# A change to a kernel

A Trainium2 kernel in raw Bass for eight cores. Each change is traced through the code before it is run; then its result is given, and at the end why.

## The inputs

The reference program's inputs, by name, type and shape, before any split over the cores:

~~~text
x: float32 [8, 256, 128]
ctx_512: float32 [8, 1601, 64]
L0_xattn_Wq: float32 [128, 128]
L0_xattn_bq: float32 [128]
L0_xattn_Wk: float32 [64, 128]
L0_xattn_bk: float32 [128]
L0_xattn_Wv: float32 [64, 128]
L0_xattn_bv: float32 [128]
L0_xattn_Wo: float32 [128, 128]
L0_xattn_bo: float32 [128]
L0_ffn_gamma1: float32 [128]
L0_ffn_Wq: float32 [128, 128]
L0_ffn_bq: float32 [128]
L0_ffn_Wdown: float32 [128, 64]
L0_ffn_bdown: float32 [64]
L0_ffn_Wup: float32 [64, 256]
L0_ffn_bup: float32 [256]
L0_ffn_Wo: float32 [128, 128]
L0_ffn_bo: float32 [128]
L0_ffn_gamma2: float32 [128]
L0_ffn_Wg: float32 [128, 8]
L0_ffn_bg: float32 [8]
L0_ffn_We: float32 [8, 128, 128]
L1_xattn_Wq: float32 [128, 1024]
L1_xattn_Wk: float32 [64, 1024]
L1_xattn_Wv: float32 [64, 1024]
L1_xattn_Wo: float32 [1024, 128]
L1_xattn_bo: float32 [128]
L1_ffn_w1: float32 [512, 128]
L1_ffn_conv_w: float32 [512, 1, 3]
L1_ffn_conv_b: float32 [512]
L1_ffn_w2: float32 [128, 512]
L2_xattn_Wq: float32 [128, 128]
L2_xattn_bq: float32 [128]
L2_xattn_Wk: float32 [64, 128]
L2_xattn_bk: float32 [128]
L2_xattn_Wv: float32 [64, 128]
L2_xattn_bv: float32 [128]
L2_ffn_macro_w: float32 [128, 4]
L2_ffn_micro_w: float32 [4, 128, 2]
L2_ffn_gate_w: float32 [8, 128, 256]
L2_ffn_up_w: float32 [8, 128, 256]
L2_ffn_down_w: float32 [8, 256, 128]
L3_xattn_Wq: float32 [128, 128]
L3_xattn_Wkv: float32 [256, 64]
L3_xattn_Wo: float32 [128, 128]
L3_ffn_gate_w: float32 [32, 128]
L3_ffn_gate_bias: float32 [32]
L3_ffn_w_gate: float32 [32, 64, 128]
L3_ffn_w_up: float32 [32, 64, 128]
L3_ffn_w_down: float32 [32, 128, 64]
L3_ffn_sh_gate: float32 [128, 128]
L3_ffn_sh_up: float32 [128, 128]
L3_ffn_sh_down: float32 [128, 128]
~~~

## The kernel

This version passes the check below. Parts that the changes do not touch are left out, as marked.

~~~python
import math
from contextlib import ExitStack
import concourse.bass as bass
from concourse import mybir
F32 = mybir.dt.float32
F16 = mybir.dt.float16
BF16 = mybir.dt.bfloat16
ALU = mybir.AluOpType
ACT = mybir.ActivationFunctionType
AX = mybir.AxisListType
P = 128
CORES = 8
B, S, D, DC, LK = 1, 256, 128, 64, 1601
NT = B * S // P
QT = S // P
KT = -(-LK // P)
LAST = LK - (KT - 1) * P
PIECES = [(0, 401), (401, 400), (801, 400), (1201, 400)]
NP_ = len(PIECES)
CB = DC + 2
# ... lines 21 to 36 left out
def semaphores(nc, stack, name):
    taken = []
    def clear():
        first = last = None
        for k, handle in enumerate(sorted(taken, key=lambda h: h.num)):
            first = handle.num if k == 0 or handle.num != last + 1 else first
            last = handle.num
            runs[first] = last
        for first, last in runs.items():
            nc.gpsimd.sem_clear(range(first, last + 1))
        nc.all_engine_barrier()
    def sem(n):
        handle = stack.enter_context(nc.semaphore(f"{name}_{n}"))
        taken.append(handle)
        return handle
    runs = {}
    stack.callback(clear)
    return sem
class Weights:
    def __init__(self, nc, stack, name, sources, views, room):
        self.tile, self.loads, self.each, start = {}, [], {}, 0
        self.nc, self.stack, self.name, self.sources = nc, stack, name, sources
        self.arrived = stack.enter_context(nc.semaphore(f"{name}_weights"))
        for n, src in sources.items():
            shape, parts = views.get(n, (src.shape, [tuple(slice(None) for _ in src.shape)]))
            words = math.prod(shape[1:])
            tile = room[0:shape[0], start:start + words]
            self.tile[n] = tile if len(shape) == 2 else tile.rearrange("p (a b) -> p a b", a=shape[1])
            self.loads += [(self.tile[n][part], src) for part in parts]
            start += words
        self.all = 16 * len(self.loads)
    def tiles(self, *names):
        return [self.tile[n] for n in names]
    def load_each(self, sp, *names):
# ... lines 71 to 76 stand in the diff
def root_ready(nc, g):
    nc.scalar.activation(g.root[:, :], g.cols[:, 0:1], ACT.Sqrt)
def layer_norm(nc, g, name, ahead):
    with ExitStack() as c:
        sem = semaphores(nc, c, name)
        sb = lambda n, s, d=F32: c.enter_context(nc.sbuf_tensor(f"{name}_{n}", s, d))
        stats = sb("stats", [P, NT, 6])
        xn = sb("xn", [P, NT, D])
        ps = c.enter_context(nc.psum_tensor(f"{name}_ps", [P, 512], F32))
        stats_done, moments_done, std_done = sem("stats_done"), sem("moments_done"), sem("std_done")
        rstd_done, xn_done, turned, xnT_done = sem("rstd_done"), sem("xn_done"), sem("turned"), sem("xnT_done")
        block = c.enter_context(nc.Block())
        @block.sync
        def _(sp):
            if ahead:
                ahead.load(sp)
# ... lines 93 to 105 left out
        def _(act):
            act.wait_ge(moments_done, NT)
            nc.scalar.activation(g.std[:, :], g.mv[:, :, 1], ACT.Sqrt, bias=g.cols[:, 0:1]).then_inc(std_done, 1)
# ... lines 109 to 129 left out
        _, n, c, _ = self.jobs[job]
        return self.raw[job % self.RAW][0:n, 0:c.stop - c.start, :]
    def load(self, sp):
        for job, (src, _, c, _) in enumerate(self.jobs):
# ... lines 134 to 139 left out
        _, n, c, parts = self.jobs[job]
# ... lines 141 to 144 left out
        _, n, c, parts = self.jobs[job]
# ... lines 146 to 151 left out
        before = [k for k in range(job) if len(self.jobs[k][3]) == 2]
# ... lines 153 to 160 left out
def small_attention(nc, g, name, w, ahead, scale, experts, first=None):
    H, DH, HG, W = 16, 8, 4, 32
    G, HV, MROW = H // HG, DH + 1, 0
    N = HG * P
    SB, MB, PB = 2, 3, 4
    CHUNKS = [list(range(2 * c, min(2 * c + 2, KT))) for c in range(-(-KT // 2))]
    NCH = len(CHUNKS)
    SIXES = [list(range(6 * c, min(6 * c + 6, KT))) for c in range(-(-KT // 6))]
    HALVES = [(0, 801), (801, 800)]
    WIDTHS = [(0, 512), (512, 512), (1024, 512), (1536, LK - 1536)]
    TAIL = len(WIDTHS) - 1
    with ExitStack() as c:
        sem = semaphores(nc, c, name)
        sb = lambda n, s, d=F32: c.enter_context(nc.sbuf_tensor(f"{name}_{n}", s, d))
        pb = lambda n, s: c.enter_context(nc.psum_tensor(f"{name}_{n}", s, F32))
        wq, wo, bq, bo = w.tiles("wq", "wo", "bq", "bo")
        raw_a, raw_b = w.tiles("wk_a", "wv_a"), w.tiles("wk_b", "wv_b")
        wk_a, wk_b, wv_a, wv_b = sb("wk_a", [P, G, P], F16), sb("wk_b", [CB, G, P], F16), sb("wv_a", [P, H * HV], F16), sb("wv_b", [CB, H * HV], F16)
        wk_c, wv_c = sb("wk_c", [CB, G, P], F16), sb("wv_c", [CB, H * HV], F16)
        bqs, bqn = sb("bqs", [P, G]), sb("bqn", [P, G])
        ctx_a, ctx_b = g.ctx_a, g.ctx_b
        k16, v = sb("k16", [P, G, LK], F16), sb("v", [P, KT, H * HV])
        kf, kneg = sb("kf", [P, 2 * G - 2, 801]), sb("kneg", [P, 801], F16)
        stats, xn = sb("stats", [P, NT, 6]), sb("xn", [P, NT, D])
        qf, qneg, q16 = sb("qf", [P, G, S]), sb("qneg", [P, S], F16), sb("q16", [P, G, HG, S], F16)
        mx, negm = sb("mx", [P, 2, HG, len(WIDTHS)]), sb("negm", [P, 2, HG], F16)
        prob = sb("prob", [P, PB, 2 * N])
        acc = sb("acc", [P, G, S])
        rec, on, onT = sb("rec", [P, QT, H]), sb("on", [P, QT, D]), sb("onT", [P, S])
        warm = sb("warm", [P, 1])
        split = ExpertSplit(nc, g, c, sem, name, experts)
        stage = sb("stage", [P, LK]) if first else None
        ps_s, ps_m = [pb(f"ps_s{i}", [P, 2 * N]) for i in range(SB)], [pb(f"ps_m{i}", [P, 512]) for i in range(MB)]
        ps_o = pb("ps_o", [P, P])
        stats_done, moments_done, std_done = sem("stats_done"), sem("moments_done"), sem("std_done")
        rstd_done, xn_done, turned, xnT_done = sem("rstd_done"), sem("xn_done"), sem("turned"), sem("xnT_done")
        wk_cast, wv_cast, wsplit, bq_done = sem("wk_cast"), sem("wv_cast"), sem("wsplit"), sem("bq_done")
        kj, k_high, k_zero, k_out, kn, kc = sem("k_made"), sem("k_high"), sem("k_first"), sem("k_out"), sem("k_negated"), sem("k_split")
        vj, vf, qj, q_out = sem("v_made"), sem("v_out"), sem("q_made"), sem("q_out")
        zeroed, out_zeroed, qx, q_step, qb = sem("zeroed"), sem("out_zeroed"), sem("q_biased"), sem("q_step"), sem("q_blocks")
        qk, ex, pv, mm, mr, nm = sem("scores"), sem("exped"), sem("pv"), sem("maxmm"), sem("maxed"), sem("negmax")
        mj, mf, ac, rc = sem("side"), sem("side_free"), sem("acc_out"), sem("recip")
# ... lines 203 to 209 stand in the diff
                    engine.wait_ge(w.each[n], 16)
            else:
                engine.wait_ge(w.arrived, w.all)
        LEAD = 4.5
# ... lines 214 to 248 stand in the diff
        for i, op in enumerate(turns):
            op["slot"], op["prior"] = ps_s[i % SB], turns[i - SB] if i >= SB else None
        def slot_free(engine, op):
            prior = op["prior"]
            if prior and prior["kind"] == "S":
                engine.wait_ge(ex, at(prior, "ex"))
            elif prior and prior["kind"] == "K" and prior["g"] == 0:
                engine.wait_ge(k_zero, prior["half"] + 1)
            elif prior and prior["kind"] == "K":
                engine.wait_ge(k_out, 2 * prior["g"] + prior["half"] - 1)
            elif prior and prior["kind"] == "QA":
                engine.wait_ge(q_out, G - 1)
            elif prior:
                engine.wait_ge(vf, prior["six"] + 1)
        lent = [op for op in plan.steps if op["kind"] in ("M", "Q1", "Q2", "T", "W", "O")]
        for i, op in enumerate(lent):
            op["bank"], op["before"] = ps_m[i % MB], lent[i - MB] if i >= MB else None
        turn_bank = ps_m[MB - 1]
        def bank_free(engine, op):
            before = op["before"]
            if before and before["kind"] == "M":
                engine.wait_ge(mr, at(before, "mr"))
            elif before:
                engine.wait_ge(mf, at(before, "mf"))
        def height(op):
            return rows(CHUNKS[op["chunk"]][0])
        block = c.enter_context(nc.Block())
        @block.sync
        def _(sp):
            if first:
# ... lines 279 to 286 stand in the diff
            if first:
                sp.wait_ge(v_in, 16)
        @block.tensor
        def _(pe):
            pe.sem_inc(pv, PB)
            def project_keys(op):
# ... lines 293 to 299 stand in the diff
                    nc.tensor.matmul(op["slot"][:, k0:k1], wk_a[:, op["g"], :], ctx_a[:, c0 + k0:c0 + k1], start=True, stop=False)
                    r = nc.tensor.matmul(op["slot"][:, k0:k1], wk_b[:, op["g"], :], ctx_b[:, c0 + k0:c0 + k1], start=False, stop=True)
                r.then_inc(kj, 1)
            def turn():
                for t in range(NT):
                    pe.wait_ge(xn_done, t + 1)
# ... lines 306 to 317 stand in the diff
                    if op["chunk"] == 0:
                        pe.wait_ge(mf, at(op["queries"], "mf"))
                    slot_free(pe, op)
                    slot = op["slot"]
                    for i, t in enumerate(CHUNKS[op["chunk"]]):
                        n = rows(t)
                        r = nc.tensor.matmul(slot[0:n, i * N:(i + 1) * N], k16[:, op["g"], t * P:t * P + n],
                                             q16[:, op["g"], :, op["q"] * P:(op["q"] + 1) * P], start=True, stop=True)
                    r.then_inc(qk, 1)
                elif k == "PV":
                    m = op["count"]["pv"] - PB - 1
                    if op["chunk"] == 0 and op["count"]["ac"] > 0:
                        pe.wait_ge(ac, at(op, "ac"))
                    elif op["chunk"] == 0:
                        pe.wait_ge(out_zeroed, 1)
                    if op["u"] == 0 and op["chunk"] in (0, 3, 6):
                        pe.wait_ge(vf, op["chunk"] // 3 + 1)
                    pe.wait_ge(ex, at(op, "pv", PB))
                    for i, t in enumerate(CHUNKS[op["chunk"]]):
                        n = rows(t)
                        for j in range(HG):
                            h0 = (op["g"] * HG + j) * HV
                            r = nc.tensor.matmul(ps_o[W * j:W * j + HV, 0:P], v[0:n, t, h0:h0 + HV],
                                                 prob[0:n, m % PB, i * N + j * P:i * N + (j + 1) * P], start=t == 0, stop=t == KT - 1)
                    r.then_inc(pv, 1)
                elif k == "M":
# ... lines 344 to 350 left out
                            pe.wait_ge(kc, 2 * op["g"] + op["piece"] - 1)
                        else:
                            pe.wait_ge(k_zero, op["piece"] + 1)
                    bank_free(pe, op)
                    bank, (k0, n) = op["bank"], WIDTHS[op["piece"]]
                    for i in range(HG if op["piece"] == TAIL else 1):
                        r = nc.tensor.matmul(bank[:, i * n:(i + 1) * n], q16[:, op["g"], op["j"] + i, op["q"] * P:(op["q"] + 1) * P],
# ... lines 358 to 372 stand in the diff
                    for i, t in enumerate(SIXES[op["six"]]):
                        n = rows(t)
                        o = op["slot"][0:n, i // 3 * 512 + i % 3 * H * HV:i // 3 * 512 + (i % 3 + 1) * H * HV]
# ... lines 376 to 400 stand in the diff
                        weights_here(pe, "wo")
                        r = nc.tensor.matmul(op["bank"][:, 0:D], onT[:, op["q"] * P:(op["q"] + 1) * P], wo[:, :], start=True, stop=True)
                    r.then_inc(mj, 1)
            plan.run(emit)
        @block.scalar
        def _(act):
            if first:
# ... lines 408 to 426 stand in the diff
            nc.scalar.activation(bqn[:, :], bqs[:, :], ACT.Identity, scale=g.cols[:, 3:4]).then_inc(bq_done, 1)
            act.wait_ge(bq_done, 2)
            def keys_out(op):
                act.wait_ge(kj, 2 * op["g"] + op["half"] + 1)
                c0, n = HALVES[op["half"]]
                if op["g"] == 0:
# ... lines 433 to 443 stand in the diff
                    n, width = height(op), N * len(CHUNKS[op["chunk"]])
                    act.wait_ge(qk, at(op, "qk"))
                    act.wait_ge(pv, at(op, "qk"))
# ... lines 447 to 454 stand in the diff
                    n, t0, t1 = rows(tiles[-1]), tiles[0], tiles[-1] + 1
                    if len(tiles) == 1:
                        nc.scalar.activation(v[0:n, t0, :], op["slot"][0:n, 0:H * HV], ACT.Copy).then_inc(vf, 1)
                    else:
                        nc.scalar.activation(v[:, t0:t1, :].rearrange("p (b t) d -> p b (t d)", b=2),
                                             op["slot"][:, :].rearrange("p (b w) -> p b w", b=2)[:, :, 0:3 * H * HV], ACT.Copy).then_inc(vf, 1)
                elif k == "Q1":
                    act.wait_ge(mj, at(op, "mj"))
# ... lines 463 to 496 stand in the diff
            for t in range(NT):
                dve.wait_ge(stats_done, t + 1)
                nc.vector.bn_aggr(g.mv[:, t, :], stats[:, t, :]).then_inc(moments_done, 1)
            dve.wait_ge(std_done, 1)
            nc.vector.reciprocal(g.rstd[:, :], g.std[:, :]).then_inc(rstd_done, 1)
# ... lines 502 to 524 stand in the diff
                nc.vector.tensor_copy(wv_c[:, :], raw_b[1][:, :]).then_inc(wv_cast, 1)
                dve.wait_ge(wv_cast, 1)
                nc.vector.scalar_tensor_tensor(wv_b[:, :], wv_c[:, :], g.cols[0:CB, 7:8], raw_b[1][:, :], ALU.mult, ALU.add).then_inc(wsplit, 1)
            def emit(op):
                k = op["kind"]
                if k == "M":
                    dve.wait_ge(mm, at(op, "mm"))
                    if op["first"] and op["u"] >= 2:
                        dve.wait_ge(nm, op["u"] - 1)
                    bank, n = op["bank"], WIDTHS[op["piece"]][1]
                    if op["piece"] == TAIL:
                        nc.vector.reduce_max(mx[:, op["par"], :, TAIL], bank[:, 0:HG * n].rearrange("p (j n) -> p j n", n=n), AX.X).then_inc(mr, 1)
# ... lines 537 to 545 stand in the diff
                    if op["u"] >= 2:
                        dve.wait_ge(mj, at(sides["Q2", op["u"] - 2], "mj"))
                    nc.vector.tensor_reduce(negm[:, op["par"], :], mx[:, op["par"], :, :], AX.X, ALU.max, negate=True).then_inc(nm, 1)
                elif k == "B":
                    if first:
                        weights_here(dve, "bo")
                        nc.vector.tensor_tensor(g.x[:, :, :], g.x[:, :, :], bo[:, None, :].broadcast_to([P, NT, D]), ALU.add).then_inc(xn_done, 1)
                elif k == "T":
                    dve.wait_ge(mj, at(op, "mj"))
                    heads = op["bank"][:, 0:H * HV].rearrange("p (h r) -> p h r", r=HV)
                    nc.vector.reciprocal(rec[:, op["q"], :], heads[:, :, DH]).then_inc(rc, 1)
                    dve.wait_ge(rc, at(op, "rc"))
                    nc.vector.tensor_tensor(on[:, op["q"], :].rearrange("p (h d) -> p h d", d=DH), heads[:, :, 0:DH],
                                            rec[:, op["q"], :, None].broadcast_to([P, H, DH]), ALU.mult).then_inc(mf, 1)
                elif k == "O":
                    dve.wait_ge(mj, at(op, "mj"))
                    if first:
                        dve.wait_ge(xn_done, NT + 1)
                    nc.vector.tensor_tensor(g.x[:, op["q"], :], op["bank"][:, 0:D], g.x[:, op["q"], :], ALU.add).then_inc(mf, 1)
# ... lines 565 to 582 stand in the diff
                    for j in range(HG):
                        part = slice(W * j, W * j + W)
                        if j:
                            pool.wait_ge(q_step, HG * op["g"] + j)
# ... lines 587 to 592 stand in the diff
                    if i:
                        pool.wait_ge(kc, i)
                    nc.gpsimd.tensor_scalar(kneg[:, 0:n], kf[:, i, 0:n], g.cols[:, 2:3], None, ALU.mult).then_inc(kn, 1)
                    pool.wait_ge(kn, i + 1)
                    c0 = HALVES[op["half"]][0]
                    nc.gpsimd.tensor_tensor(k16[:, op["g"], c0:c0 + n], kf[:, i, 0:n], kneg[:, 0:n], ALU.add).then_inc(kc, 1)
                elif k == "E":
                    split.rest(pool, op["job"])
            plan.run(emit)
def wide_attention(nc, g, name, w, ahead, H, HG, DH, scale, combined, biased):
    G = H // HG
    C1 = DC + 1
    N = HG * S
    PAIR = 2 // HG
    PB, SB, MB = 8, 3, 3
    POOLED = 9
    SV = KT - POOLED + 1
    total = B * G
    with ExitStack() as c:
        sem = semaphores(nc, c, name)
        sb = lambda n, s, d=F32: c.enter_context(nc.sbuf_tensor(f"{name}_{n}", s, d))
        pb = lambda n, s: c.enter_context(nc.psum_tensor(f"{name}_{n}", s, F32))
        wq, wk, wv, bo = w.tiles("wq", "wk", "wv", "bo")
        wo = w.tile["wo"] if combined else None
        bq = w.tile["bq"] if biased else None
        wqk = sb("wqk", [P, H, P])
        bqk = sb("bqk", [1, P]) if biased else None
        wvo = sb("wvo", [P, G, D])
        k_a, k_b, v = g.ctx_a, g.ctx_b, g.ctx_v
        q_a, q_b = sb("q_a", [P, 4, N], F16), sb("q_b", [C1, 4, N], F16)
        mx, negm = sb("mx", [P, QT, HG, NP_]), sb("negm", [P, QT, HG], F16)
        prob = sb("prob", [P, PB, N])
        sum_p, sum_v = sb("sum_p", [P, 2, N]), sb("sum_v", [P, 2, N])
        acc, rec, on = sb("acc", [P, S]), sb("rec", [P, S]), sb("on", [P, G, S])
        warm = sb("warm", [P, 1])
        layer_norm(nc, g, name + "n", ahead)
        ps_s, ps_m = [pb(f"ps_s{i}", [P, 512]) for i in range(SB)], [pb(f"ps_m{i}", [P, 512]) for i in range(MB)]
        ps_o, ps_w = pb("ps_o", [P, 512]), pb("ps_w", [P, 512])
        qk, ex, pv, mm, mr, nm = sem("scores"), sem("exped"), sem("pv"), sem("maxmm"), sem("maxed"), sem("negmax")
        mj, mf, qc = sem("side"), sem("side_free"), sem("q_cast")
        ac, od = sem("acc_out"), sem("normed")
        sp_, sv = sem("sum_pool"), sem("sum_vector")
        LEAD = 8
        timed = []
        for s in range(total):
            base = KT * s
# ... lines 639 to 652 left out
        incs = {"S": dict(qk=1, ex=1), "PV": dict(pv=1), "M": dict(mm=1, mr=1), "MF": dict(nm=1),
# ... lines 654 to 658 left out
        def _(pe):
            pe.sem_inc(pv, PB)
            pe.wait_ge(w.arrived, w.all)
            def emit(op):
                k = op["kind"]
                if k == "S":
# ... lines 665 to 668 left out
                    bank = ps_s[(op["count"]["qk"] - 1) % SB]
# ... lines 670 to 672 left out
                elif k == "PV":
# ... lines 674 to 678 left out
                    for j in range(HG):
                        r0 = DC * (t % 2 if PAIR == 2 else j)
# ... lines 681 to 683 left out
                elif k == "M":
# ... lines 685 to 689 left out
                    r0 = DC * (op["q"] % 2)
                    nc.tensor.matmul(ps_m[(op["count"]["mm"] - 1) % MB][:, 0:n], q_a[r0:r0 + DC, op["par4"], q0:q0 + P],
                                     g.ctx_hi[r0:r0 + DC, k0:k0 + n], start=True, stop=True).then_inc(mm, 1)
                elif k in ("F", "Q1", "Q2", "N", "O"):
# ... lines 694 to 708 left out
                    elif k == "Q2":
                        pe.wait_ge(nm, at(op, "nm"))
                        for j in range(HG):
                            for q in range(QT):
                                c0 = j * S + q * P
# ... lines 714 to 718 left out
                            r = nc.tensor.matmul(ps_w[rows_ * j:rows_ * j + rows_, 0:S], g.ones[:, 0:rows_], sum_v[:, op["par"], j * S:(j + 1) * S],
                                                 start=True, stop=True)
# ... lines 721 to 797 left out
                    nc.vector.tensor_tensor(dst, dst, sum_p[:, op["par"], :], ALU.add).then_inc(sv, 1)
# ... lines 799 to 839 left out
def folded_attention(nc, g, name, w, ahead, scale):
    H, HG = 16, 2
    G = H // HG
    C1 = DC + 1
    N = HG * S
    SB, MB, PB = 2, 2, 4
    CHUNKS = [list(range(2 * c, min(2 * c + 2, KT))) for c in range(-(-KT // 2))]
    NCH = len(CHUNKS)
    SUMS = NCH
    with ExitStack() as c:
        sem = semaphores(nc, c, name)
        sb = lambda n, s, d=F32: c.enter_context(nc.sbuf_tensor(f"{name}_{n}", s, d))
        pb = lambda n, s: c.enter_context(nc.psum_tensor(f"{name}_{n}", s, F32))
        bo = w.tile["bo"]
        wqk, wvo = g.wqk, g.wvo
        stats, xn = sb("stats", [P, NT, 6]), sb("xn", [P, NT, D])
        q_a, q_b = sb("q_a", [P, 4, N], F16), sb("q_b", [C1, 4, N], F16)
        mx, negm = sb("mx", [P, QT, HG, NP_]), sb("negm", [P, QT, HG], F16)
        prob = sb("prob", [P, PB, 2 * N])
        sum_w, total = sb("sum_w", [P, 2, 2 * N]), sb("total", [P, 2, N])
        acc, rec = sb("acc", [P, 2, S]), sb("rec", [P, 2, QT, HG])
        warm = sb("warm", [P, 1])
        ps_s, ps_m = [pb(f"ps_s{i}", [P, 2 * N]) for i in range(SB)], [pb(f"ps_m{i}", [P, 512]) for i in range(MB)]
        ps_o, ps_w = pb("ps_o", [P, 512]), pb("ps_w", [P, 512])
        stats_done, moments_done, std_done = sem("stats_done"), sem("moments_done"), sem("std_done")
        rstd_done, xn_done, turned, xnT_done = sem("rstd_done"), sem("xn_done"), sem("turned"), sem("xnT_done")
        qk, ex, pv, mm, mr, nm = sem("scores"), sem("exped"), sem("pv"), sem("maxmm"), sem("maxed"), sem("negmax")
        mj, mf, qc = sem("side"), sem("side_free"), sem("q_cast")
        ac, xs, sp_ = sem("acc_out"), sem("x_added"), sem("summed")
        LEAD = 4.5
        timed = []
        for s in range(G):
            base = KT * s
# ... lines 873 to 882 left out
        incs = {"S": dict(qk=1, ex=1), "PV": dict(pv=1), "M": dict(mm=1, mr=1), "MF": dict(nm=1),
# ... lines 884 to 895 left out
        def _(pe):
            pe.sem_inc(pv, PB)
            def keep_busy():
                nc.tensor.matmul(ps_s[1][:, 0:512], g.ctx_a[:, 0:P], g.ctx_a[:, 0:512], start=True, stop=True)
# ... lines 900 to 904 left out
            def emit(op):
                k = op["kind"]
                if k == "S":
# ... lines 908 to 911 left out
                    for i, t in enumerate(CHUNKS[op["chunk"]]):
                        n, bank = rows(t), slice(i * N, (i + 1) * N)
# ... lines 914 to 937 left out
                elif k in ("Q1", "Q2", "N", "O"):
# ... lines 939 to 945 left out
                    elif k == "Q2":
                        pe.wait_ge(nm, at(op, "nm"))
                        for j in range(HG):
                            for q in range(QT):
                                c0 = j * S + q * P
# ... lines 951 to 956 left out
                                r = nc.tensor.matmul(ps_w[:, q * HG + j:q * HG + j + 1], total[:, op["par"], c0:c0 + P], g.ones[:, 0:1], start=True, stop=True)
# ... lines 958 to 960 left out
                            r = nc.tensor.matmul(ps_w[:, q * HG * D:(q + 1) * HG * D], acc[:, op["par"], q * P:(q + 1) * P],
                                                 wvo[:, op["s"], :, :].rearrange("p j d -> p (j d)"), start=True, stop=True)
# ... lines 963 to 1084 left out
        sem = semaphores(nc, c, name)
# ... lines 1086 to 1115 left out
def head_mix_ffn(nc, g, name, w, ahead, next_scale):
    H, DH, E = 16, 8, 8
    C3 = 3 * D
    with ExitStack() as c:
        sem = semaphores(nc, c, name)
        sb = lambda n, s, d=F32: c.enter_context(nc.sbuf_tensor(f"{name}_{n}", s, d))
        pb = lambda n, s, d=F32: c.enter_context(nc.psum_tensor(f"{name}_{n}", s, d))
# ... lines 1123 to 1128 left out
            wqkv, wdT, wup, wo, bdown, brow, bo, gamma = w.tiles("wq", "wdT", "wup", "wo", "bdown", "brow", "bo", "gamma1")
# ... lines 1130 to 1165 left out
                    wq, wk, wv, wo_n = ahead.tiles("wq", "wk", "wv", "wo")
# ... lines 1167 to 1410 left out
def conv_ffn(nc, g, name, w, ahead):
    F = 512
    FC = F // P
    with ExitStack() as c:
        sem = semaphores(nc, c, name)
        sb = lambda n, s, d=F32: c.enter_context(nc.sbuf_tensor(f"{name}_{n}", s, d))
        pb = lambda n, s, d=F32: c.enter_context(nc.psum_tensor(f"{name}_{n}", s, d))
# ... lines 1418 to 1522 left out
        def _(dve):
# ... lines 1524 to 1551 left out
            def emit(kind, t, b):
                if kind == "quant":
                    free(dve, s["turn"], t)
                    free1(dve, s["quant"], t)
                    N = 7
# ... lines 1557 to 1592 left out
                elif kind == "quant2":
# ... lines 1594 to 1596 left out
                    N = 5
# ... lines 1598 to 1616 left out
def expert_ffn(nc, g, name, w, ahead, NF, FE, shared, routing, beside):
# ... lines 1618 to 1625 left out
    with ExitStack() as c:
        sem = semaphores(nc, c, name)
        sb = lambda n, s, d=F32: c.enter_context(nc.sbuf_tensor(f"{name}_{n}", s, d))
        pb = lambda n, s, d=F32: c.enter_context(nc.psum_tensor(f"{name}_{n}", s, d))
# ... lines 1630 to 1638 left out
        warm = sb("warm", [P, 1])
# ... lines 1640 to 1642 left out
        logits, out, turned, sig = sem("logits"), sem("out"), sem("turned"), sem("sig")
# ... lines 1644 to 1760 left out
class PairedRouting:
    G, EPS = 4, 1e-9
    @staticmethod
    def tiles(sb, w):
        return dict(top=sb("r_top", [P, NT]), eq=sb("r_eq", [P, NT, 4]), den=sb("r_den", [P, NT]), inv=sb("r_inv", [P, NT]),
                    us=sb("r_us", [P, NT, 4]), ui=sb("r_ui", [P, NT, 4]), order=w.tile["order"], done=sb("r_done", [P, 1]))
    @staticmethod
    def route(nc, step, sg, comb, x):
        G = PairedRouting.G
        v, T = nc.vector, [P, NT, G]
# ... lines 1771 to 1786 left out
class GroupedRouting:
    G, PER, TOPG, SCALE, TAKEN = 8, 4, 4, 2.5, -3.0e38
    @staticmethod
    def tiles(sb, w):
        E = 32
        return dict(bias=w.tile["bias"], sc=sb("r_sc", [P, NT, E]), hi=sb("r_hi", [P, NT, 8, 2]), lo=sb("r_lo", [P, NT, 8, 2]),
                    a=sb("r_a", [P, NT, 8]), b=sb("r_b", [P, NT, 8]), gs=sb("r_gs", [P, NT, 8]),
                    gt=sb("r_gt", [P, NT, 8, 8]), eq=sb("r_eq", [P, NT, 8, 8]), before=w.tile["before"],
                    m8=sb("r_m8", [P, NT, 8]), left=sb("r_left", [P, NT, E]), w=sb("r_w", [P, NT, E]), sum=sb("r_sum", [P, NT]),
                    inv=sb("r_inv", [P, NT]), done=sb("r_done", [P, 1]))
    @staticmethod
    def route(nc, step, sg, comb, x):
        R, v, E = GroupedRouting, nc.vector, 32
# ... lines 1800 to 1845 left out
        g.xnT = sb("xnT", [P, B, S])
        g.mv = sb("mv", [P, NT, 2])
        g.std, g.rstd = sb("std", [P, NT]), sb("rstd", [P, NT])
        g.ident, g.ones = sb("ident", [P, P]), sb("ones", [P, P])
        g.cols = sb("cols", [P, 10])
# ... lines 1851 to 1857 left out
        g.ident16 = sb("ident16", [P, P], F16)
        g.ctx_a, g.ctx_b, g.ctx_v = sb("ctx_a", [P, LK], F16), sb("ctx_b", [CB, LK], F16), sb("ctx_v", [P, KT, DC])
        g.ctx_hi = sb("ctx_hi", [P, LK], F16)
        g.wqk, g.wvo = sb("wqk", [P, 16, 2, DC]), sb("wvo", [P, 8, 2, D])
# ... lines 1862 to 1883 left out
        for k, (_, run, _, _) in enumerate(phases):
# ... lines 1885 to 1903 left out
    part = np.arange(P)
    cols = np.zeros((P, 10), np.float32)
# ... lines 1906 to 1917 left out
        wq = np.zeros((P, 16, 32), np.float32)
# ... lines 1919 to 1995 left out
~~~

## The check

Each version is built for the chip and then run in the instruction-level simulator with its race detector on. The run must end, and the outputs must be finite and agree with the reference within bounds. A version can fail by a data race, a semaphore race, a deadlock, NaN or inf, wrong values, a read of memory that it has not written, or a refusal by the build. The simulator fills memory that was never written with NaN and refuses most reads of bytes that still belong to an earlier tile.

## Change 1, to the kernel above

~~~diff
--- before.py
+++ after.py
@@ -71,6 +71,9 @@
         for n in names:
             self.each[n] = self.stack.enter_context(self.nc.semaphore(f"{self.name}_{n}_here"))
             sp.dma_start(self.tile[n], self.sources[n]).then_inc(self.each[n], 16)
+    def load_part(self, sp, n, key, part):
+        self.each[key] = self.stack.enter_context(self.nc.semaphore(f"{self.name}_{key}_here"))
+        sp.dma_start(self.tile[n][:, part, :], self.sources[n][:, part, :]).then_inc(self.each[key], 16)
     def load(self, sp):
         for dst, src in self.loads:
             sp.dma_start(dst, src).then_inc(self.arrived, 16)
@@ -203,7 +206,7 @@
         if first:
             x_in, c_in, id_in, v_in = sem("x_in"), sem("c_in"), sem("ident_in"), sem("ctx_v_in")
             ctx_in, ctx_cast, ctx_split = [sem(f"ctx_in{h}") for h in range(2)], sem("ctx_cast"), sem("ctx_split")
-            made, ones_row = sem("made"), sem("ones_row")
+            made, ones_row, ones_made = sem("made"), sem("ones_row"), sem("ones_made")
         def weights_here(engine, *names):
             if first:
                 for n in names:
@@ -214,35 +217,40 @@
         head = -KT - LEAD
         timed = []
         timed += [(head - 3, dict(kind="Q1", g=0)), (head - 2.9, dict(kind="QD", g=0))]
+        timed += [(head - 1 if first else head - 3.1, dict(kind="K", g=0, half=0)), (head - 0.9, dict(kind="K", g=0, half=1)), (head - 0.8, dict(kind="KW"))]
         for h in range(2):
-            timed += [(head - 1 + 0.1 * h, dict(kind="K", g=0, half=h)), (head - 0.5 + 2 * h, dict(kind="K0", half=h))]
-        timed.append((head + 0.5, dict(kind="QA")))
+            timed.append((head - 0.5 + 2 * h, dict(kind="K0", half=h)))
+        timed.append((head + 3.7, dict(kind="QA")))
         for n in range(1, G):
             for h in range(2):
-                timed += [(head + 1.5 + 1.4 * (2 * (n - 1) + h), dict(kind="K", g=n, half=h)), (head + 1.6 + 1.4 * (2 * (n - 1) + h), dict(kind="KD", g=n, half=h))]
-            timed.append((head + 1.7 + 1.4 * (2 * (n - 1) + 1), dict(kind="QD", g=n)))
+                timed += [(head + 1.2 + 1.4 * (2 * (n - 1) + h), dict(kind="K", g=n, half=h)), (head + 1.3 + 1.4 * (2 * (n - 1) + h), dict(kind="KD", g=n, half=h))]
+            timed.append((head + 1.4 + 1.4 * (2 * (n - 1) + 1), dict(kind="QD", g=n)))
         for k in range(len(SIXES)):
-            timed.append((head + 9.9 + 1.4 * k, dict(kind="V", six=k)))
+            timed.append((head + 9.6 + 1.4 * k, dict(kind="V", six=k)))
         for u in range(G * QT):
             base = KT * u
             window = base + head
             f = dict(u=u, g=u // QT, q=u % QT, par=u % 2)
             q2 = dict(kind="Q2", **f)
+            last = base + 13.1
             timed += [(base - LEAD - 0.1, dict(kind="MF", **f)), (base - LEAD + 0.2, q2)]
             pieces = [(j, k) for k in range(TAIL) for j in range(HG)] + [(0, TAIL)]
             for i, (j, k) in enumerate(pieces):
                 timed.append((window + i * KT / len(pieces), dict(kind="M", j=j, piece=k, first=i == 0, **f)))
             for k in range(NCH):
                 timed += [(base + 2 * k - 2, dict(kind="S", chunk=k, queries=q2, **f)),
-                          (base + 2 * min(k | 1, NCH - 1) + 2.5 + 0.01 * (k % 2), dict(kind="PV", chunk=k, **f))]
+                          (base + (2 * (k | 1) + 2.6 if k < NCH - 3 else last + 1.5 * (k == NCH - 1 and u == G * QT - 1)), dict(kind="PV", chunk=k, **f))]
             timed.append((base + KT + 1.9, dict(kind="A", **f)))
             if f["g"] == G - 1:
-                timed += [(base + KT + 3.6, dict(kind="T", **f)), (base + KT + 6.6, dict(kind="W", **f)), (base + KT + 8.6, dict(kind="O", **f))]
+                turned_back = dict(kind="T", **f)
+                timed += [(base + KT + 3.6, turned_back), (base + KT + 6.6, dict(kind="W", **f)), (base + KT + 8.6, dict(kind="O", **f))]
+                if u == G * QT - 1:
+                    timed.append((base + KT - 1, dict(kind="TA", last=turned_back, **f)))
         timed.append((4, dict(kind="B")))
         timed += [(KT * (1.8 + 5.8 * k / len(split.jobs)), dict(kind="E", job=k)) for k in range(len(split.jobs))]
-        incs = {"S": dict(qk=1, ex=1), "PV": dict(pv=1), "M": dict(mm=1, mr=1), "MF": dict(nm=1), "K": {}, "K0": {}, "KD": {}, "V": {}, "QA": {},
+        incs = {"S": dict(qk=1, ex=1), "PV": dict(pv=1), "M": dict(mm=1, mr=1), "MF": dict(nm=1), "K": {}, "K0": {}, "KD": {}, "KW": {}, "V": {}, "QA": {},
                 "Q1": dict(mj=1, mf=1), "QD": {}, "Q2": dict(mj=1, mf=1),
-                "A": dict(ac=1), "T": dict(mj=1, mf=1, rc=1), "W": dict(mj=1, mf=1), "O": dict(mj=1, mf=1), "B": {}, "E": {}}
+                "A": dict(ac=1), "TA": {}, "T": dict(mj=1, mf=1, rc=1), "W": dict(mj=1, mf=1), "O": dict(mj=1, mf=1), "B": {}, "E": {}}
         plan = Plan(timed, incs, dict(qk=0, ex=0, pv=PB, mm=0, mr=0, nm=0, mj=0, mf=1, ac=0, rc=0))
         sides = {(op["kind"], op["u"]): op for op in plan.steps if op["kind"] == "Q2"}
         turns = [op for op in plan.steps if op["kind"] in ("S", "K", "V", "QA")]
@@ -279,8 +287,12 @@
                 sp.dma_start(g.x[:, :, :], first["x"]).then_inc(x_in, 16)
                 sp.dma_start(g.cols[:, :], first["cols"]).then_inc(c_in, 16)
                 sp.dma_start(g.ident[:, :], first["ident"]).then_inc(id_in, 16)
-                w.load_each(sp, "wk_a", "wk_b")
-                w.load_each(sp, "wq", "bq", "wv_a", "wv_b", "wo", "bo")
+                for n in ("wk_a", "wk_b", "wq"):
+                    w.load_part(sp, n, n + "0", slice(0, 1))
+                w.load_each(sp, "bq")
+                for n in ("wk_a", "wk_b", "wq"):
+                    w.load_part(sp, n, n + "1", slice(1, G))
+                w.load_each(sp, "wv_a", "wv_b", "wo", "bo")
                 sp.dma_start(g.ctx_v[:, :, :], first["ctxV"]).then_inc(v_in, 16)
             ahead.load(sp)
             split.load(sp)
@@ -293,7 +305,7 @@
                 if first and op["g"] == 0:
                     pe.wait_ge(ctx_split, op["half"] + 1)
                     pe.wait_ge(ones_row, 1)
-                pe.wait_ge(wsplit, 1)
+                pe.wait_ge(wsplit, 1 if op["g"] == 0 else 2)
                 slot_free(pe, op)
                 c0, n = HALVES[op["half"]]
                 for k0, k1 in ((0, 512), (512, n)):
@@ -306,12 +318,21 @@
                     if first and t == 0:
                         pe.wait_ge(id_in, 16)
                     nc.tensor.transpose(turn_bank[:, t * P:(t + 1) * P], xn[:, t, :], g.ident[:, :]).then_inc(turned, 1)
+            def keep_busy(times):
+                for k in range(times):
+                    nc.tensor.matmul(ps_m[1][:, 0:P], g.ones[:, :], g.ones[:, :], start=True, stop=True)
             if first:
-                turn()
-            else:
-                for op in turns[0:2]:
-                    project_keys(op)
-                turn()
+                pe.wait_ge(ones_made, 1)
+            keep_busy(8 if first else 4)
+            turn()
+            if first:
+                keep_busy(2)
+            def turn_back(op, bank, groups):
+                taken = g.ident[:, :].rearrange("p (h r) -> p h r", r=W)[:, :, 0:HV]
+                for gg in groups:
+                    r = nc.tensor.matmul(bank[:, gg * HG * HV:(gg + 1) * HG * HV].rearrange("p (h d) -> p h d", d=HV),
+                                         acc[:, gg, op["q"] * P:(op["q"] + 1) * P], taken, start=True, stop=True)
+                return r
             def emit(op):
                 k = op["kind"]
                 if k == "S":
@@ -358,15 +379,17 @@
                                              k16[:, op["g"], k0:k0 + n], start=True, stop=True)
                     r.then_inc(mm, 1)
                 elif k == "K":
-                    if first or op["g"]:
-                        project_keys(op)
+                    project_keys(op)
+                    if op["g"] == 0 and op["half"] == 1:
+                        keep_busy(2)
                 elif k == "QA":
+                    weights_here(pe, "wq1")
                     slot_free(pe, op)
                     for n in range(1, G):
                         r = nc.tensor.matmul(op["slot"][:, (n - 1) * S:n * S], wq[:, n, :], g.xnT[:, 0, :], start=True, stop=True)
                     r.then_inc(qj, 1)
                 elif k == "V":
-                    pe.wait_ge(wsplit, 2)
+                    pe.wait_ge(wsplit, 3)
                     if first:
                         pe.wait_ge(ctx_split, 2)
                     slot_free(pe, op)
@@ -376,25 +399,25 @@
                         nc.tensor.matmul(o, ctx_a[:, t * P:t * P + n], wv_a[:, :], start=True, stop=False)
                         r = nc.tensor.matmul(o, ctx_b[:, t * P:t * P + n], wv_b[:, :], start=False, stop=True)
                     r.then_inc(vj, 1)
+                elif k == "TA":
+                    bank_free(pe, op["last"])
+                    pe.wait_ge(ac, (G - 1) * QT)
+                    turn_back(op, op["last"]["bank"], range(G - 1))
                 elif k in ("Q1", "Q2", "T", "W", "O"):
                     bank_free(pe, op)
                     pe.wait_ge(mf, at(op, "mf", 1))
                     if k == "Q1":
                         if op["g"] == 0:
                             pe.wait_ge(xnT_done, 1)
-                            weights_here(pe, "wq")
+                            weights_here(pe, "wq0")
                         r = nc.tensor.matmul(op["bank"][:, 0:S], wq[:, op["g"], :], g.xnT[:, 0, :], start=True, stop=True)
                     elif k == "Q2":
                         pe.wait_ge(nm, at(op, "nm"))
                         for j in range(HG):
-                            r0 = W * j + MROW
-                            r = nc.tensor.matmul(op["bank"][r0:r0 + 1, 0:P], negm[:, op["par"], j:j + 1], g.ident16[:, :], start=True, stop=True)
+                            r = nc.tensor.matmul(op["bank"][MROW:MROW + 1, j * P:(j + 1) * P], negm[:, op["par"], j:j + 1], g.ident16[:, :], start=True, stop=True)
                     elif k == "T":
                         pe.wait_ge(ac, op["u"] + 1)
-                        taken = g.ident[:, :].rearrange("p (h r) -> p h r", r=W)[:, :, 0:HV]
-                        for gg in range(G):
-                            r = nc.tensor.matmul(op["bank"][:, gg * HG * HV:(gg + 1) * HG * HV].rearrange("p (h d) -> p h d", d=HV),
-                                                 acc[:, gg, op["q"] * P:(op["q"] + 1) * P], taken, start=True, stop=True)
+                        r = turn_back(op, op["bank"], range(G) if op["u"] < G * QT - 1 else [G - 1])
                     elif k == "W":
                         r = nc.tensor.transpose(op["bank"][:, 0:P], on[:, op["q"], :], g.ident[:, :])
                     elif k == "O":
@@ -408,19 +431,28 @@
                 for h, (c0, n) in enumerate(HALVES):
                     for part in range(2):
                         act.dma_start(stage[part * DC:(part + 1) * DC, c0:c0 + n], first["ctxT"][:, c0:c0 + n]).then_inc(ctx_in[h], 16)
+                act.wait_ge(ones_made, 1)
+                nc.scalar.activation(warm[:, :], g.ones[:, 0:1], ACT.Sqrt)
                 act.wait_ge(c_in, 16)
             act.wait_ge(moments_done, NT)
             nc.scalar.activation(g.std[:, :], g.mv[:, :, 1], ACT.Sqrt, bias=g.cols[:, 0:1]).then_inc(std_done, 1)
-            nc.scalar.activation(warm[:, :], g.cols[:, 0:1], ACT.Exp)
-            weights_here(act, "wk_a", "wk_b")
-            nc.scalar.activation(wk_a[:, :, :], raw_a[0][:, :, :], ACT.Copy)
-            nc.scalar.activation(wk_c[:, :, :], raw_b[0][:, :, :], ACT.Copy).then_inc(wk_cast, 1)
+            def keys_cast(part, *names):
+                weights_here(act, *names)
+                nc.scalar.activation(wk_a[:, part, :], raw_a[0][:, part, :], ACT.Copy)
+                nc.scalar.activation(wk_c[:, part, :], raw_b[0][:, part, :], ACT.Copy).then_inc(wk_cast, 1)
+            def context_high(h):
+                act.wait_ge(ctx_in[h], 32)
+                c0, n = HALVES[h]
+                nc.scalar.activation(g.ctx_hi[:, c0:c0 + n], stage[:, c0:c0 + n], ACT.Copy).then_inc(ctx_cast, 1)
+            keys_cast(slice(0, 1), "wk_a0", "wk_b0")
             if first:
-                act.wait_ge(turned, NT)
-                nc.scalar.activation(g.xnT[:, 0, :], turn_bank[:, 0:S], ACT.Copy).then_inc(xnT_done, 1)
-                for h, (c0, n) in enumerate(HALVES):
-                    act.wait_ge(ctx_in[h], 32)
-                    nc.scalar.activation(g.ctx_hi[:, c0:c0 + n], stage[:, c0:c0 + n], ACT.Copy).then_inc(ctx_cast, 1)
+                context_high(0)
+            else:
+                keys_cast(slice(1, G))
+            act.wait_ge(turned, NT)
+            nc.scalar.activation(g.xnT[:, 0, :], turn_bank[:, 0:S], ACT.Copy).then_inc(xnT_done, 1)
+            if first:
+                context_high(1)
             weights_here(act, "bq")
             nc.scalar.activation(bqs[:, :], bq[:, :], ACT.Copy, scale=scale).then_inc(bq_done, 1)
             act.wait_ge(bq_done, 1)
@@ -433,11 +465,6 @@
                     nc.scalar.activation(k16[:, 0, c0:c0 + n], op["slot"][:, 0:n], ACT.Copy).then_inc(k_high, 1)
                 else:
                     nc.scalar.activation(kf[:, 2 * op["g"] - 2 + op["half"], 0:n], op["slot"][:, 0:n], ACT.Copy).then_inc(k_out, 1)
-            if not first:
-                for op in turns[0:2]:
-                    keys_out(op)
-                act.wait_ge(turned, NT)
-                nc.scalar.activation(g.xnT[:, 0, :], turn_bank[:, 0:S], ACT.Copy).then_inc(xnT_done, 1)
             def emit(op):
                 k = op["kind"]
                 if k == "S":
@@ -447,8 +474,10 @@
                     m = op["count"]["qk"] - 1
                     nc.scalar.activation(prob[0:n, m % PB, 0:width], op["slot"][0:n, 0:width], ACT.Exp).then_inc(ex, 1)
                 elif k == "K":
-                    if first or op["g"]:
-                        keys_out(op)
+                    keys_out(op)
+                elif k == "KW":
+                    if first:
+                        keys_cast(slice(1, G), "wk_a1", "wk_b1")
                 elif k == "V":
                     act.wait_ge(vj, op["six"] + 1)
                     tiles = SIXES[op["six"]]
@@ -463,34 +492,33 @@
                     nc.scalar.activation(qneg[:, :], op["bank"][:, 0:S], ACT.Identity, bias=bqn[:, 0:1], scale=g.cols[:, 9:10]).then_inc(qx, 1)
                     nc.scalar.activation(qf[:, 0, :], op["bank"][:, 0:S], ACT.Identity, bias=bqs[:, 0:1], scale=g.cols[:, 1:2]).then_inc(mf, 1)
                 elif k == "QA":
+                    nc.scalar.activation(warm[:, :], g.cols[:, 0:1], ACT.Exp)
                     act.wait_ge(qj, 1)
                     for n in range(1, G):
                         nc.scalar.activation(qf[:, n, :], op["slot"][:, (n - 1) * S:n * S], ACT.Identity, bias=bqs[:, n:n + 1],
                                              scale=g.cols[:, 1:2]).then_inc(q_out, 1)
                 elif k == "Q2":
                     act.wait_ge(mj, at(op, "mj"))
-                    for j in range(HG):
-                        r0 = W * j + MROW
-                        r = nc.scalar.activation(q16[r0:r0 + 1, op["g"], j, op["q"] * P:(op["q"] + 1) * P], op["bank"][r0:r0 + 1, 0:P], ACT.Copy)
-                    r.then_inc(mf, 1)
+                    nc.scalar.activation(q16[MROW:MROW + 1, op["g"], :, op["q"] * P:(op["q"] + 1) * P],
+                                         op["bank"][MROW:MROW + 1, 0:N].rearrange("p (j q) -> p j q", j=HG), ACT.Copy).then_inc(mf, 1)
                 elif k == "E":
                     split.round(act, op["job"])
                 elif k == "A":
                     act.wait_ge(pv, at(op, "pv"))
                     nc.scalar.activation(acc[:, op["g"], op["q"] * P:(op["q"] + 1) * P], ps_o[:, 0:P], ACT.Copy).then_inc(ac, 1)
+                    if op["u"] == G * QT - 1:
+                        root_ready(nc, g)
                 elif k == "W":
                     act.wait_ge(mj, at(op, "mj"))
                     nc.scalar.activation(onT[:, op["q"] * P:(op["q"] + 1) * P], op["bank"][:, 0:P], ACT.Copy).then_inc(mf, 1)
             plan.run(emit)
-            root_ready(nc, g)
         @block.vector
         def _(dve):
             dve.sem_inc(mf, 1)
             nc.vector.memset(ps_o[:, :], 0.0).then_inc(out_zeroed, 1)
             if first:
+                nc.vector.memset(g.ones[:, :], 1.0).then_inc(ones_made, 1)
                 nc.vector.memset(g.ones2[:, :], 1.0)
-                nc.vector.memset(g.ones[:, :], 1.0)
-                nc.vector.memset(ctx_b[DC:CB, :], 1.0).then_inc(ones_row, 1)
                 dve.wait_ge(x_in, 16)
             for t in range(NT):
                 nc.vector.bn_stats(stats[:, t, :], g.x[:, t, :]).then_inc(stats_done, 1)
@@ -502,23 +530,22 @@
             dve.wait_ge(rstd_done, 1)
             for t in range(NT):
                 nc.vector.tensor_scalar(xn[:, t, :], g.x[:, t, :], g.mv[:, t, 0:1], g.rstd[:, t:t + 1], ALU.subtract, ALU.mult).then_inc(xn_done, 1)
-            dve.wait_ge(wk_cast, 1)
-            nc.vector.scalar_tensor_tensor(wk_b[:, :, :], wk_c[:, :, :], g.cols[0:CB, 7:8], raw_b[0][:, :, :], ALU.mult, ALU.add).then_inc(wsplit, 1)
+            def keys_rest(part, casts):
+                dve.wait_ge(wk_cast, casts)
+                nc.vector.scalar_tensor_tensor(wk_b[:, part, :], wk_c[:, part, :], g.cols[0:CB, 7:8], raw_b[0][:, part, :], ALU.mult, ALU.add).then_inc(wsplit, 1)
+            keys_rest(slice(0, 1), 1)
             if first:
-                dve.wait_ge(id_in, 16)
-                nc.vector.tensor_copy(g.ident16[:, :], g.ident[:, :]).then_inc(made, 1)
                 for h, (c0, n) in enumerate(HALVES):
                     dve.wait_ge(ctx_cast, h + 1)
                     nc.vector.scalar_tensor_tensor(ctx_a[:, c0:c0 + n], g.ctx_hi[:, c0:c0 + n], g.cols[:, 4:5], stage[:, c0:c0 + n], ALU.mult, ALU.add)
                     nc.vector.tensor_copy(ctx_b[0:DC, c0:c0 + n], g.ctx_hi[0:DC, c0:c0 + n]).then_inc(ctx_split, 1)
+                dve.wait_ge(id_in, 16)
+                nc.vector.tensor_copy(g.ident16[:, :], g.ident[:, :]).then_inc(made, 1)
             def keys_split(op):
                 dve.wait_ge(k_high, op["half"] + 1)
                 c0, n = HALVES[op["half"]]
                 part = k16[:, 0, c0:c0 + n]
                 nc.vector.scalar_tensor_tensor(part, part, g.cols[:, 2:3], turns[op["half"]]["slot"][:, 0:n], ALU.mult, ALU.add).then_inc(k_zero, 1)
-            if not first:
-                for op in turns[0:2]:
-                    keys_split(op)
             def values_split():
                 weights_here(dve, "wv_a", "wv_b")
                 nc.vector.tensor_copy(wv_a[:, :], raw_a[1][:, :])
@@ -537,9 +564,11 @@
                     else:
                         nc.vector.reduce_max(mx[:, op["par"], op["j"], op["piece"]:op["piece"] + 1], bank[:, 0:n], AX.X).then_inc(mr, 1)
                 elif k == "K0":
-                    if first:
-                        keys_split(op)
+                    keys_split(op)
                     if op["half"] == 1:
+                        keys_rest(slice(1, G), 2)
+                elif k == "K":
+                    if op["g"] == 2 and op["half"] == 0:
                         values_split()
                 elif k == "MF":
                     dve.wait_ge(mr, at(op, "mr"))
@@ -565,18 +594,19 @@
             plan.run(emit)
         @block.gpsimd
         def _(pool):
-            for n in range(G):
-                nc.gpsimd.memset(q16[:, n, :, :], 0.0).then_inc(zeroed, 1)
             if first:
-                nc.gpsimd.memset(g.wvo[:, :, :, :], 0.0)
+                nc.gpsimd.memset(ctx_b[DC:CB, :], 1.0).then_inc(ones_row, 1)
+                pool.wait_ge(ones_row, 1)
+            nc.gpsimd.memset(q16[:, 0, :, :], 0.0).then_inc(zeroed, 1)
             def emit(op):
                 k = op["kind"]
                 if k == "QD":
                     if op["g"] == 0:
                         pool.wait_ge(qx, 1)
                         pool.wait_ge(mf, at(op, "mf"))
-                        pool.wait_ge(zeroed, G)
+                        pool.wait_ge(zeroed, 1)
                     else:
+                        pool.wait_ge(zeroed, op["g"] + 1)
                         pool.wait_ge(q_out, op["g"])
                         nc.gpsimd.tensor_scalar(qneg[:, :], qf[:, op["g"], :], g.cols[:, 3:4], None, ALU.mult).then_inc(qx, 1)
                         pool.wait_ge(qx, op["g"] + 1)
@@ -587,6 +617,11 @@
                         nc.gpsimd.tensor_tensor(q16[part, op["g"], j, :], qf[part, op["g"], :], qneg[part, :], ALU.add).then_inc(q_step, 1)
                     pool.wait_ge(q_step, HG * op["g"] + HG)
                     pool.sem_inc(qb, 1)
+                    if op["g"] == 0:
+                        for n in range(1, G):
+                            nc.gpsimd.memset(q16[:, n, :, :], 0.0).then_inc(zeroed, 1)
+                        if first:
+                            nc.gpsimd.memset(g.wvo[:, :, :, :], 0.0)
                 elif k == "KD":
                     i, n = 2 * op["g"] - 2 + op["half"], HALVES[op["half"]][1]
                     pool.wait_ge(k_out, i + 1)
~~~

### Trace

1. Hunks in the diff's order.
- `load_part`: one DMA per slice of a 3-D weight, with its own semaphore under `key`.
- `ones_made` is added.
- `timed`: new times for K, KW, QA, KD, QD, V, PV and a new TA; `incs` gains KW and TA.
- sync: wk_a, wk_b and wq are loaded as slice 0, then slices 1 to 3.
- PE: `wsplit` thresholds are 1, 2 and 3; `keep_busy` writes `ps_m[1]`; `turn_back` is shared by TA and T; Q2 writes one row of 512 columns.
- ACT: the key cast is in two parts, `context_high` is split around the turn, Exp warms at QA, Q2 is one copy, and `root_ready` moves into A.
- DVE: `keys_rest` is in two parts, `values_split` moves to K g=2 half=0, and the `g.ones` memset goes first.
- Pool: the `ctx_b` row memset arrives; zeroing of `q16` groups 1 to 3 and of `g.wvo` follows QD 0.

2. Weights keys. First phase: the waits name wk_a0, wk_b0, wq0, bq, wk_a1, wk_b1, wq1, wv_a, wv_b and, by line, wo and bo. Sync traces first and fills each key. Remaining printed waits name no plain "wk_a" or "wq". Otherwise `w.arrived` is used and the name is ignored. The sliced tiles are already indexed as `[:, part, :]`. Each semaphore has one DMA of 16 and a wait for 16, so no two DMAs share a count.

3. Order of `turns`. KT=13, head=-17.5. K00 -18.5 (or -20.6), K01 -18.4, K10 -16.3, K11 -14.9, QA -13.8, K20 -13.5, K21 -12.1, K30 -10.7, K31 -9.3, V0 -7.9, V1 -6.5, V2 -5.1, S0 -2.
Slots alternate. K10 waits `k_zero` 1, K11 `k_zero` 2, QA `k_out` 1, K20 `k_out` 2, K21 `q_out` 3, K30 `k_out` 3, K31 `k_out` 4, V0 5, V1 6, V2 `vf` 1. Each is the last reader of the slot. `keys_split` takes `turns[0]` and `turns[1]`, still K00 and K01 in both forms.

4. Can the head deadlock? K10 on PE needs `wsplit` 2, which DVE gives in K0 half 1 (-16.0), after K0 half 0 (-18), M0 (-17.5) and M1 (-16.5). PE issues M0 and M1 before K10. `keys_rest` needs `wk_cast` 2: ACT does it at KW (-18.3), right after K01, or in the prelude of a later phase. K0 half 1 needs `k_high` 2 from K01. None of these needs work that stands behind K10 on PE.
QD 1 on Pool sits at -14.7, before QA at -13.8, and waits `q_out` 1. QA needs `k_out` 1 and `wq1`, neither from Pool, so Pool only waits. V waits `wsplit` 3: `values_split` is at -13.5 on DVE, V0 at -7.9.

5. First-phase prelude. PE waits `ones_made`, then turns after `xn_done`. ACT: std, first cast, context half 0, then `turned`. DVE gives xn and `keys_rest` before it waits `ctx_cast`; ACT's half 1 comes after the turn, which needs only DVE work already issued and the `ident` load (`id_in`). `ident16` is now made after the splits; its reader Q2 follows `nm`, a later DVE instruction. DVE's `g.cols` read follows `std_done`, itself after `c_in`. The order closes.

6. Who writes the ones row? Pool: `memset(ctx_b[DC:CB, :], 1.0).then_inc(ones_row, 1)`. Rows 64 and 65 do not meet DVE's rows 0 to 63. K with g=0 waits `ones_row`, and V follows on PE. `warm` reads `g.ones` after `ones_made`; its second write, in QA, follows `bq_done` waits that are past the first.

7. `keep_busy` against bank users. Lent op 0 is Q1 (`ps_m[0]`), op 1 is M0 (`ps_m[1]`), op 2 is M1 (`ps_m[2]`, the turn bank). The last `keep_busy` is at K01, -18.4; M0 is at -17.5 on the same PE queue, and the Trainium skill says matmuls complete in program order. Before M0 no engine reads `ps_m[1]`. M1's bank was read by the xnT copy, and Q1 waited `xnT_done`.

8. PV order. Times: k=0,1 at base+4.6; k=2,3 at +8.6; k=4,5,6 at +13.1 (chunk 6 of u=7 at +14.6). The tie-break is gone. Plan's sort is left out; the former times also tied (B with an S at 4), so ties do not break it, and insertion is in rising k.
Exp of S number c waits for PV c-4. The next unit's S1 (c=9) needs PV 5, chunk 4, which PE issues at +13.1, after S1's matmul at +13. That matmul waits only `ex` of S6, whose exp needs chunk 2. PV 4 to 6 need exps already ahead of S1 on ACT. So S1 is freed. S4' (c=12) needs PV0' at +17.6, which needs A at +14.9; A needs PV 6 at +13.1. For u=7, PV 6 at 105.6 precedes A at 105.9.

9. TA: u=7, base 91, at 103. T(7) at 107.6 has `before` = T(6), since W(6) and O(6) take the other banks. Does `op["last"]` own a bank? The loop over `lent` sets it on plan's dicts; `queries=q2` already relies on such a reference carrying its count. `bank_free` waits T(6)'s mf, `ac` 6 covers u=1, 3, 5, so groups 0 to 2 of q=1 are there. T then writes columns 108 to 143 with start. Does that destroy TA's columns? The Trainium skill's PSUM page says the first-matmul flag clears bits, not data, and nothing accumulates here. DVE reads after T's mj, which PE raises last.

10. Q2: four outputs `[0:1, j*128:(j+1)*128]` fill exactly one 2 KiB bank, again without accumulation. ACT copies `[1, 4, 128]` into `q16[0:1, g, :, q]`, shapes equal, partition 0. Is the value right for j=1 to 3? Row 32j of k16 used to multiply the negative max; now row 0 does. Groups of 32 rows are built alike by head, so row 0 holds the same constant that served j=0; the array that builds it is left out. Outside `part`, `q16` is zero from memset, so nothing else enters. All M of that unit precede `nm`.

11. Pool zeroing. QD 0 waits `zeroed` 1; groups 1 to 3 follow it, and QD g waits g+1 before its adds. Only Pool increments it. Q2's write to row 0 is ordered after QD by `qb` (for unit 0 by `q_step`), M and `nm`. `root_ready` in A writes only `g.root`, after the last exp.

12. Weighing: no fault found. The riskiest new access is T(7) completing a bank that TA filled, closed by `bank_free(pe, op["last"])` and `pe.wait_ge(ac, (G - 1) * QT)`. What is left rests on the unseen Plan and the constant row. The forecast is that it passes.

Verdict before the run: it passes the check (chance of passing: 84 in 100).

### Result

The version deadlocked.

~~~text
DeadlockException: Deadlock detected!
simulate(): machine quiescent with 29 timeline(s) still parked — deadlock:
  core 0 I-1327: parked on SemWait { wait: SyncWait { sync_type: semaphore, id: 140, ant_name: Some("a0_pv"), wait_mode: sem_ge_imm, wait_value: Some(16), wait_reg: None }, receive_overhead_ns: 8 }
  core 0 I-1647: parked on SemWait { wait: SyncWait { sync_type: semaphore, id: 141, ant_name: Some("a0_maxmm"), wait_mode: sem_ge_imm, wait_value: Some(49), wait_reg: None }, receive_overhead_ns: 7 }
  core 0 I-1885: parked on SemWait { wait: SyncWait { sync_type: semaphore, id: 106, ant_name: Some("a0_e_rounded"), wait_mode: sem_ge_imm, wait_value: Some(2), wait_reg: None }, receive_overhead_ns: 35 }
[cut]
~~~

## Trying a fix

The printed part of the cut message has a wait for `a0_pv` 16 and one for `a0_maxmm` 49. By the waits in the code, ACT needs the first before the exp of S 15 (unit 2, chunk 1), DVE the second for M 49. PV 11 gives `pv` 16: unit 1, chunk 4, meant for 26.1. But `last = base + 13.1` is added to `base` again, so it sits at 13 + 13 + 13.1 = 39.1. PE reaches S 17 at 30, whose slot waits for `ex` 16, the very exp that ACT holds. M 48 (29.5) is issued and M 49 (30.5) is not, which fits. `a0_e_rounded` likely follows. Unit 0 hides the slip, since its base is 0. A repair must count `base` once, keeping the grouped PV order; making `last` a relative offset does so.

~~~diff
--- before.py
+++ after.py
@@ -233,5 +233,5 @@
             f = dict(u=u, g=u // QT, q=u % QT, par=u % 2)
             q2 = dict(kind="Q2", **f)
-            last = base + 13.1
+            last = 13.1
             timed += [(base - LEAD - 0.1, dict(kind="MF", **f)), (base - LEAD + 0.2, q2)]
             pieces = [(j, k) for k in range(TAIL) for j in range(HG)] + [(0, TAIL)]
~~~

Chunks 4 to 6 now come at base + 13.1 in every unit, before A at base + 14.9 and before the next unit's first PV. PV 11 returns to 26.1, ahead of S 17 at 30, so the cycle opens. For unit 7 the last PV is at 105.6, before A at 105.9. The risk is a second fault in parts the run never reached, such as TA with T, or in the unseen row constants of the new Q2. Chance of passing: 88 in 100.

The patched version passed the check.

The pass confirms that adding `base` once removes the deadlock and leaves no fault that the check finds; the patched version was not run on a chip. The patch cures the fault and gives up nothing of the change. "PV 11 gives `pv` 16: unit 1, chunk 4" holds only for the intended order: in the failing plan that PV is unit 2, chunk 0, at 30.6. "Chunks 4 to 6 now come at base + 13.1 in every unit" has one exception: chunk 6 of unit 7 comes at base + 14.6. The remark on `a0_e_rounded` guesses at left-out lines. `Plan` is left out too, so that it orders the steps by time is inferred; the waits for 16 and 49 fit that order.

## Why change 1 failed

Counts follow plan order. In the failing order 7 PVs come from u=0 and 4 from u=1, at 17.6 and 21.6, so the twelfth is u=2, chunk 0, at 30.6. That is still behind the S at 30 on PE, so the cycle stands. A second edge closes it too: that PV waits `ac` for A of u=1, planned at 27.9, behind the held exp on ACT.

The rule is that an engine working in order cannot reach an increment queued behind its own wait, when that wait needs a second engine which is itself waiting for the increment. It comes from the code's queues and waits. Before the change, `base + 2 * min(k | 1, NCH - 1) + 2.5` counted `base` once, which put the twelfth PV at 25.5.

On a chip this version would hang too: the Trainium skill's page "Debugging Trainium Hangs" names unsatisfiable semaphore waits as a cause.

The trace in hindsight. Step 8 went wrong at "k=4,5,6 at +13.1 (chunk 6 of u=7 at +14.6)". It did not expand `last` together with the `base +` in front of it.

Its conclusions fall with that. "So S1 is freed" does not hold from u=1 on. "PV 6 at 105.6 precedes A at 105.9" is false for the failing version: for u=7 the expression gives 91 + 104.1 + 1.5 = 196.6, well after A. It became true in the patched version. Only u=0, where `base` is 0, matches the step.

The rule it stated, that the exp of S number c waits for PV c-4, was correct. Counting PVs up to the sixteenth exp would have shown the cycle. The forecast in step 12 rested on step 8, and its "What is left rests on the unseen Plan and the constant row" was false: the fault was in the printed `timed` lines.

To carry over. When a schedule expression gains a named time, substitute it in full for a unit whose base is not zero, then count the increments issued ahead of each wait in the resulting order.
